# A change to a kernel

A Trainium2 kernel in raw Bass. Each change is traced through the code before it is run; then its result is given, and at the end why.

## The inputs

From the reference program:

~~~python
kernel_name = 'mk_cond_seq_d4_seqx_r4_a5e1bf'
~~~

The reference program's inputs, by name, type and shape:

~~~text
x: float32 [8, 512, 256]
cond_256: float32 [8, 64]
L0_cond_norm_w: float32 [256, 64]
L0_cond_up_w: float32 [2048, 256]
L0_cond_down_w: float32 [256, 1024]
L1_cond_Wd: float32 [128, 256]
L1_cond_bd: float32 [128]
L1_cond_Wu: float32 [256, 128]
L1_cond_bu: float32 [256]
L1_cond_Wdd: float32 [32768, 64]
L1_cond_bdd: float32 [32768]
L1_cond_Wdu: float32 [32768, 64]
L1_cond_bdu: float32 [32768]
L2_cond_attn_gamma_w: float32 [256, 64]
L2_cond_attn_beta_w: float32 [256, 64]
L2_cond_W_q: float32 [256, 256]
L2_cond_W_k: float32 [256, 256]
L2_cond_W_v: float32 [256, 256]
L2_cond_W_o: float32 [256, 256]
L2_cond_attn_alpha_w: float32 [256, 64]
L2_cond_ffn_gamma_w: float32 [256, 64]
L2_cond_ffn_beta_w: float32 [256, 64]
L2_cond_gate_w: float32 [1024, 256]
L2_cond_hidden_w: float32 [1024, 256]
L2_cond_out_w: float32 [256, 1024]
L2_cond_out_b: float32 [256]
L2_cond_ffn_alpha_w: float32 [256, 64]
L3_cond_weight: float32 [256]
L3_cond_bias: float32 [256]
L3_cond_lin_w: float32 [256, 64]
L3_cond_lin_b: float32 [256]
~~~

## The kernel

This version passes the check below. Parts that the changes do not touch are left out, as marked.

~~~python
from contextlib import ExitStack
import concourse.bass as bass
from concourse import mybir
F32 = mybir.dt.float32
F32R = mybir.dt.float32r
BF16 = mybir.dt.bfloat16
ACT = mybir.ActivationFunctionType
ALU = mybir.AluOpType
AX = mybir.AxisListType.X
P = 128
NB, L, D = 8, 512, 256
KD = D // P
C = 64
FF = 1024
KF = FF // P
BN = 128
NH, DH = 16, 16
GH = 4
# ... lines 19 to 26 left out
STORES = 2
# ... lines 28 to 33 left out
(C_NORM, C_GA, C_BA, C_AA, C_GF, C_BF, C_AF, C_LIN) = range(8)
# ... lines 35 to 45 left out
def build(nc, x, xT, condT, cond_w, vec, up_wT, down_wT, gen_w, gen_base, gen_bias,
          wqT, wkT, wvT, woT, gate_wT, hid_wT, out_wT, outT):
    ctx = ExitStack()
    with ctx:
        names = [0]
        def sb(c, name, shape, dt=F32):
            names[0] += 1
            return c.enter_context(nc.sbuf_tensor(f"{name}_{names[0]}", shape, dt))
        def pb(c, name, shape, dt=F32):
# ... lines 55 to 58 left out
        xres = sb(ctx, "xres", [P, NB, KD, L])
        gen = sb(ctx, "gen", [P, NB, 512])
        cv = sb(ctx, "cv", [P, 8, KD, NB])
        vecs = sb(ctx, "vecs", [P, 6, KD])
        c3 = sb(ctx, "c3", [P, KD, NB])
        w2 = sb(ctx, "w2", [P, KD])
        afob = sb(ctx, "afob", [P, KD, NB])
        mean_w = sb(ctx, "mean_w", [P, P])
        eps6 = sb(ctx, "eps6", [P, 1])
        eps5 = sb(ctx, "eps5", [P, 1])
# ... lines 69 to 85 left out
def all_stages(nc, ctx, sb, pb, sem, x, xT, condT, cond_w, vec, up_wT, down_wT,
# ... lines 87 to 89 left out
    with ctx:
# ... lines 91 to 114 left out
        def at(name, shape, dtype=F32):
            size = 2 if dtype == BF16 else 4
            for n in shape[1:]:
                size *= n
            t = nc.alloc_sbuf_tensor_at(name, shape, dtype, offset=place[0])
            place[0] += size
            assert size % 32 == 0 and place[0] <= place[1]
            return t
# ... lines 123 to 127 left out
        down_raw = chunk[1][:].rearrange("p a b -> p (a b)")[:, 0:KF * D]
        gen_out = [at(f"gen_out{i}", [P, L]) for i in range(ROUNDS)]
        bias = at("bias", [P, 512])
        condw = at("condw", [C, 8, D])
        region(0, EARLY)
        w_hi = {n: at(f"w{n}_hi", [P, KD, D], F32R) for n in "qk"}
        w_lo = {n: at(f"w{n}_lo", [P, KD, D], F32R) for n in "qk"}
# ... lines 135 to 148 left out
        raw_w = [at(f"{n}_raw", [P, KD * FF]) for n in ("gate", "hid", "out")]
# ... lines 150 to 153 left out
        out_lo = at("out_lo", [P, KF, D], F32R)
# ... lines 155 to 165 left out
        qT = at("qT", [P, KF, P], BF16)
        dq = at("dq", [P, KF, D], BF16)
        x1 = at("x1", [P, D])
        sq = at("sq", [P, D])
# ... lines 170 to 184 left out
        out_hi0 = at("out_hi0", [P, KF // 2, D], F32R)
        region(EARLY + RING + half_ring, half_ring)
        ffn_lo[0] = at("ffn_lo0", [P, KD, L], F32R)
        out_hi1 = at("out_hi1", [P, KF // 2, D], F32R)
        out_hi = (out_hi0, out_hi1)
        region(EARLY + 2 * RING, GH * KT * L * 4)
        ffn_hi[1] = at("ffn_hi1", [P, KD, L], F32R)
# ... lines 192 to 198 stand in the diff
        rstd = at("rstd", [P, L])
        silu = [shared[:, n * L:(n + 1) * L] for n in range(2)]
        p_f = shared[:, 2 * L:3 * L]
        region(EARLY + 2 * RING + GH * KT * L * 4, EARLY + LATE - (EARLY + 2 * RING + GH * KT * L * 4))
        vaug = at("vaug", [P, KT, NH, DH + 1])
        oaug = [at(f"oaug{i}", [P, L]) for i in range(2)]
        opk = at("opk", [P, KD, L])
        with ExitStack() as banks:
            gate_ps = pb(banks, "gate_ps", [P, FF])
            val_ps = pb(banks, "val_ps", [P, FF])
            qT_ps = pb(banks, "qT_ps", [P, KF, P], BF16)
# ... lines 210 to 214 left out
        av_ps = pb(ctx, "av_ps", [P, L])
        misc = pb(ctx, "misc_ps", [P, L])
        fgate_ps = [mx_ps[n][:] for n in range(2)]
        fhid_ps = [st_ps[n][:, 0] for n in range(2)]
        fout_ps = [st_ps[n][:, 1] for n in range(2)]
        A = {n: sem(ctx, "a_" + n) for n in (
            "up0_loaded up1_loaded up2_loaded up3_loaded down_loaded norm_loaded small_loaded cond_zeroed cond_loaded xT0_loaded xT1_loaded x0_loaded xT_loaded x_loaded "
            "chunk0_loaded chunk1_loaded base_loaded consts ident up_hi up_lo down_abs wsum wq_chain down_q "
            "cond_ps cv cvx c3 sq_chain ssq r0sq r0 xs_f xs_hi xs gate_done gelu val_done h qchain q "
            "qT_ps qT down x1 x1T_ps x1T gen_zeroed gen_ps gen gen0_stored gen1_stored gen_loaded gend basev").split()}
        S = {n: sem(ctx, "b_" + n) for n in (
            "wv av_zeroed minus vaug_ones raw_hi raw_lo setup "
            "x1_hi x1_lo g_hi g_lo l1d_ps dn_f dn_hi dn_lo l1u_ps x2 sqa addA suma_ps lna rn "
            "t h h_hi h_lo qk_ps qk_hi qk_lo qk0_out qk1_out v_ps vtmp vaug "
            "mx_zeroed mx_ready mx_free mT m_hi m_lo max_out "
            "st_ready exp av_step oaug oden0_out oden1_out opk0_in opk1_in dens_in lnd rcp rec_out den_in on on_hi on_lo op_ps x3 "
            "sqf addF sumf_ps lnf rf").split()}
        ring = [sem(ctx, f"b_ring{g}_loaded") for g in range(NG)]
# ... lines 233 to 239 stand in the diff
            return slice(c, c + 512)
        def round_of(n):
            return divmod(n - 2, ROUNDS) if 2 <= n < 2 + NCHUNK * ROUNDS else None
        def flags(j):
            return (j, 0 <= j + 1 < NB, 0 <= j < NB, 0 <= j - 1 < NB, 0 <= j - 2 < NB)
        def opening(step):
            order = [(j, i) for j in (-1, 0) for i in range(NH)]
# ... lines 247 to 252 left out
        def iterations(eng):
            for j in (1, 2):
                yield flags(j)
            with eng.Fori(3, NB - 1) as j:
                yield (j, True, True, True, True)
            for j in (NB - 1, NB):
                yield flags(j)
        def wait(eng, name, count):
            if not (isinstance(count, int) and count <= 0):
                eng.wait_ge(S[name], count)
        def wait_apart(eng, name, count, held):
            if isinstance(count, int):
# ... lines 265 to 268 left out
        def one(ap, i):
            return ap[:, bass.ds(i, 1)]
        def x_of(b, k):
            return one(xres, b)[:, :, k].rearrange("p a t -> p (a t)")
        def x_all(b):
            return one(xres, b).rearrange("p a k t -> p (a k) t")
# ... lines 275 to 281 left out
        def normalise_heads(engine, eng, f):
            wait(eng, "den_in", 32 * (f + 1))
            for par in range(2):
                eng.wait_ge(S[f"opk{par}_in"], 128 * (f + 1))
            engine.tensor_tensor(opk[:], opk[:], hf[:], ALU.mult).then_inc(S["on"], 1)
        def low_heads(engine, eng, f):
            wait(eng, "on_hi", f + 1)
            engine.tensor_tensor(m_lo[:], opk[:], m_hi[:].bitcast(F32), ALU.subtract).then_inc(S["on_lo"], 1)
        ALL_SCORES = KT * NH * NB
        ALL_STEPS = 4 * NG * NB
        def batches(eng):
            yield 0, 0, True, False
            yield 1, 1, True, True
            with eng.Fori(1, NB // 2 - 1) as pair:
                for par in range(2):
# ... lines 297 to 303 stand in the diff
        PIECES = [(0, 0), (0, 1), (1, 0), (1, 1), (2, 0), (2, 1)]
        def piece(n, half):
            raw = raw_w[n][:].rearrange("p (k n) -> p k n", k=KF if n == 2 else KD)
            if n == 2:
                rows = slice(half * KF // 2, (half + 1) * KF // 2)
                return raw[:, rows], out_hi[half][:], out_lo[:, rows]
            c = slice(half * FF // 2, (half + 1) * FF // 2)
# ... lines 311 to 314 left out
        def _(sp):
            sp.dma_start(xres[:, 0], xT[0].rearrange("(k p) t -> p k t", p=P)).then_inc(A["xT0_loaded"], 16)
# ... lines 317 to 321 left out
            sp.dma_start(down_raw.rearrange("p (k n) -> p k n", k=KF),
                         down_wT.rearrange("(k p) n -> p k n", p=P)).then_inc(A["down_loaded"], 16)
            for b in range(1, NB):
                sp.dma_start(xres[:, b], xT[b].rearrange("(k p) t -> p k t", p=P)) \
# ... lines 326 to 328 left out
            sp.dma_start(bias[:], gen_bias).then_inc(A["base_loaded"], 16)
# ... lines 330 to 344 left out
            def load_ring(b, g):
                if isinstance(b, int) and b == 0:
# ... lines 347 to 349 left out
                for par in range(2):
                    sp.wait_ge(S[f"qk{par}_out"], 16 * 2 * STORES * (b + 1))
                for dram, dst in ((qo_dram, qring), (ko_dram, kring)):
                    heads = dram[bass.ds(b, 1), g * GH:(g + 1) * GH, :, :].rearrange(
# ... lines 354 to 356 left out
            def store_max(b, g):
                wait(sp, "m_lo", NG * b + g + 1)
                for part in range(MPARTS):
                    sp.dma_start(max_dram[bass.ds(b, 1), g, part].rearrange("a r n q -> (a n) r q"),
                                 mparts[:, part].bitcast(F32)).then_inc(S["max_out"], 16)
            def load_max(b, g):
                wait(sp, "max_out", 16 * MPARTS * (NG * b + g + 1))
                rows = max_dram[bass.ds(b, 1), g].rearrange("a m (s r) n q -> (a m) s (r n q)", r=GH // 2 * KT)
# ... lines 365 to 368 left out
            def store_parts(p, m):
                wait(sp, "qk_lo", 4 * p + m + 1)
                dram = (qo_dram, ko_dram)[m // 2]
                rows = dram[bass.ds(p, 1), (m % 2) * 8:(m % 2) * 8 + 8, :, :].rearrange(
                    "a h (d s) q -> (a h d) s q", s=SLOTS)
                hi, lo = stage[m % 2][:, 0:1, :], stage[m % 2][:, 1:2, :]
                pair = stage[m % 2][:, 0:2, :] if m // 2 else hi.broadcast_to([P, 2, L])
                for slots, src in ((slice(0, 2), pair), (slice(2, 3), hi if m // 2 else lo)):
                    sp.dma_start(rows[:, slots, :], src.bitcast(F32)).then_inc(S[f"qk{m % 2}_out"], 16)
            def store_heads(b, g):
# ... lines 379 to 381 left out
                sp.dma_start(den_dram[bass.ds(b, 1), GH * g:GH * (g + 1), :].rearrange("a h q -> (a h) q"),
                             oaug[g % 2][DH:DH + 97:32, :]).then_inc(S[f"oden{g % 2}_out"], 16)
# ... lines 384 to 387 left out
            def spread_sums(f, p):
                if p is not None:
                    wait_apart(sp, "v_ps", 2 * (p + 1), (S["raw_lo"], 3))
# ... lines 391 to 393 left out
                for k in range(KD):
                    src = rec_dram[bass.ds(f, 1), 8 * k:8 * k + 8, :].rearrange("a h q -> (a h) q")
                    sp.dma_start(hf[:, k], src.unsqueeze(1).broadcast_to([8, DH, L])).then_inc(S["den_in"], 16)
            def compact(dram, f):
                return dram[bass.ds(f, 1)].rearrange("a h (r c) -> (a h r) c", c=NH * L // P)
            def gather_sums(f):
                for half in range(2):
                    wait_apart(sp, f"oden{half}_out", 16 * NG // 2 * (f + 1), (S["raw_lo"], 3))
# ... lines 402 to 412 left out
            def step(j, has_a, has_p, has_b, has_f, i):
# ... lines 414 to 430 left out
                if i == 7 and has_p:
                    load_ring(p, 0)
                    if isinstance(j, int) and j == 0:
# ... lines 434 to 438 left out
                if i == 10 and has_b:
                    store_heads(b, 0)
                if i == 11 and has_p:
                    load_ring(p, 2)
                if i == 11 and has_b:
                    store_heads(b, 1)
                if i == 13 and has_p:
# ... lines 446 to 465 stand in the diff
                if ends:
# ... lines 467 to 473 stand in the diff
            nc.gpsimd.memset(ones[:], 1.0).then_inc(A["consts"], 1)
            nc.gpsimd.memset(mean_w[:], 1.0 / D).then_inc(A["consts"], 1)
            nc.gpsimd.memset(eps6[:], 1e-6).then_inc(A["consts"], 1)
            nc.gpsimd.memset(eps5[:], 1e-5).then_inc(A["consts"], 1)
            nc.gpsimd.memset(ident[:], 0.0).then_inc(A["ident"], 1)
            nc.gpsimd.memset(ident_b[:], 0.0).then_inc(A["ident"], 1)
            pool.wait_ge(A["ident"], 2)
# ... lines 481 to 486 left out
            def sub(out, a, b):
                return nc.gpsimd.tensor_tensor(out, a, b, ALU.subtract)
# ... lines 489 to 494 left out
            def step(j, has_a, has_p, has_b, has_f, i):
# ... lines 496 to 500 left out
                if isinstance(j, int) and j == 1 and i == 0:
# ... lines 502 to 511 left out
                if i == 5 and has_a:
                    wait(pool, "x1_hi", a + 1)
                    sub(m_lo[:], x_all(a), m_hi[:].bitcast(F32)).then_inc(S["x1_lo"], 1)
# ... lines 515 to 521 left out
                if i == 12 and has_a:
                    wait(pool, "sqa", a + 1)
                    nc.gpsimd.tensor_tensor(tmp[:], hf[:, 0], hf[:, 1], ALU.add).then_inc(S["addA"], 1)
                if i == 14 and has_f:
# ... lines 526 to 528 left out
                    nc.gpsimd.tensor_tensor(tmp[:], hf[:, 0], hf[:, 1], ALU.add).then_inc(S["addF"], 1)
# ... lines 530 to 532 left out
                if i == NH - 1 and has_a:
# ... lines 534 to 536 left out
                    for k in range(KD):
                        nc.gpsimd.tensor_tensor(hf[:, k], x_of(a, k), rn[:], ALU.mult).then_inc(S["t"], 1)
            for n, w in enumerate("qko"):
# ... lines 540 to 545 left out
            for turn in iterations(pool):
                for i in range(NH):
                    step(*turn, i)
# ... lines 549 to 551 left out
        def _(act):
# ... lines 553 to 558 left out
            def copy_cond(m0, m1):
                nc.scalar.activation(cv[:, m0:m1].rearrange("p m k b -> p (m k b)"),
                                     gen_ps[:, m0 * KD * NB:m1 * KD * NB], ACT.Copy).then_inc(A["cv"], 1)
# ... lines 562 to 571 left out
            def roots(n0, n1):
                act.wait_ge(A["sq_chain"], n1)
                act.wait_ge(A["consts"], 4)
                nc.scalar.activation(rms[:, n0:n1], ssq[:, n0:n1], ACT.Sqrt,
                                     bias=eps6[:], scale=1.0 / D).then_inc(A["r0sq"], 1)
# ... lines 577 to 587 left out
            def later_condition():
                act.wait_ge(A["cond_ps"], 2)
                copy_cond(1, 8)
                act.wait_ge(A["cv"], 2)
# ... lines 592 to 623 left out
            def evac_heads(b, g):
                wait(act, "av_step", 4 * (NG * b + g + 1))
                wait(act, f"opk{g % 2}_in", 64 * (2 * b + g // 2))
                wait(act, f"oden{g % 2}_out", 16 * (2 * b + g // 2))
                copy(oaug[g % 2][:], av_ps[:]).then_inc(S["oaug"], 1)
            def log_mean(out, ps, ready, count, name):
                wait(act, ready, count)
                nc.scalar.activation(out, ps, ACT.Ln, bias=eps6[:]).then_inc(S[name], 1)
            def root(out, count, ln_name, name):
                wait_apart(act, ln_name, count, (S["raw_hi"], 3))
                nc.scalar.activation(out, out, ACT.Exp, scale=-0.5).then_inc(S[name], 1)
            def step(j, has_a, has_p, has_b, has_f, i):
                a, p, b, f = j + 1, j, j - 1, j - 2
                if i == 0 and has_p:
                    for k in range(KD):
                        wait(act, "t", KD * p + k + 1)
                        nc.scalar.activation(hf[:, k], hf[:, k], ACT.Identity,
                                             scale=cv[:, C_GA, k, bass.ds(p, 1)],
                                             bias=cv[:, C_BA, k, bass.ds(p, 1)]).then_inc(S["h"], 1)
                if 2 <= i < 6 and has_p:
# ... lines 644 to 647 left out
                    wait(act, f"qk{m % 2}_out", 16 * STORES * (2 * p + m // 2))
                    copy(stage[m % 2][:, 0], misc[:]).then_inc(S["qk_hi"], 1)
                if i == 5 and has_a:
                    wait(act, "qk_ps", 4 * a)
                    copy(m_hi[:], x_all(a)).then_inc(S["x1_hi"], 1)
                if i in (6, 7) and has_p:
                    u = i - 6
                    wait(act, "v_ps", 2 * p + u + 1)
                    wait(act, "vaug", KT * p)
                    copy(vtmp[:, 2 * u:2 * u + 2].rearrange("p t n -> p (t n)"), misc[:]).then_inc(S["vtmp"], 1)
                if i == 8 and has_a:
# ... lines 659 to 662 left out
                    if has_p:
                        wait(act, "qk0_out", 16 * STORES * 2 * (p + 1))
# ... lines 665 to 675 left out
                if has_b:
# ... lines 677 to 682 left out
                    for half in range(2):
                        wait(act, "st_ready", 2 * h + half + 1)
                        nc.scalar.activation(pbuf[g % 2][:, i % GH, 2 * half:2 * half + 2], st_ps[half][:],
                                             ACT.Exp, scale=float(DH) ** -0.5).then_inc(S["exp"], 1)
                if i == 5 and has_f:
                    wait_apart(act, "dens_in", 16 * (f + 1), (S["raw_hi"], 3))
                    nc.scalar.activation(dens[:], dens[:], ACT.Ln).then_inc(S["lnd"], 1)
                    wait_apart(act, "lnd", f + 1, (S["raw_hi"], 3))
                    nc.scalar.activation(dens[:], dens[:], ACT.Exp, scale=-1.0).then_inc(S["rcp"], 1)
# ... lines 692 to 695 left out
                if i == 1 and has_a:
                    act.wait_ge(A["gend"], a + 1 if isinstance(a, int) else NB)
# ... lines 698 to 701 left out
                if i == 11 and has_a:
# ... lines 703 to 705 left out
                    nc.scalar.activation(hf[:], x_all(a), ACT.Square).then_inc(S["sqa"], 1)
                if i == 13 and has_f:
# ... lines 708 to 710 left out
                    nc.scalar.activation(hf[:], x_all(f), ACT.Square).then_inc(S["sqf"], 1)
# ... lines 712 to 716 left out
            for i in range(NB // 2):
                first, last = i == 0, i == NB // 2 - 1
                for c in range(2):
                    for t in range(KT):
# ... lines 721 to 732 left out
                        nc.scalar.activation(gelu[:], gate_ps[:], ACT.Gelu,
                                             scale=r0[:, bass.ds(n, 1)]).then_inc(A["gelu"], 1)
# ... lines 735 to 747 left out
                        if n == 18:
                            high_weights("qk")
# ... lines 750 to 763 left out
            for turn in iterations(act):
                for i in range(NH):
                    step(*turn, i)
            for b, par, makes, ends in batches(act):
                for f in range(KF):
                    n = KF * b + f
                    if makes:
                        wait_ffn(act, "gate_done", n + 1)
                        wait_ffn(act, "pf", n - 1)
# ... lines 773 to 801 stand in the diff
                if isinstance(b, int):
                    if b < 2:
                        dve.wait_ge(A[f"xT{b}_loaded"], 16)
                    else:
                        dve.wait_ge(A["xT_loaded"], 16 * (NB - 2))
                if not (isinstance(b, int) and b == 0):
                    dve.wait_ge(A["xs_hi"], b)
                    dve.wait_ge(A["xs"], b)
                for k in range(KD):
                    ins = nc.vector.tensor_scalar(
                        xs_f[:, k], xres[:, bass.ds(b, 1), k].rearrange("p a t -> p (a t)"),
                        cv[:, C_NORM, k, bass.ds(b, 1)], None, ALU.mult)
                ins.then_inc(A["xs_f"], 1)
            def low_x(b, par):
                dve.wait_ge(A["xs_hi"], b + 1)
                if not (isinstance(b, int) and b < 2):
                    dve.wait_ge(A["val_done"], 4 * (b - 1))
                nc.vector.tensor_tensor(xs_lo[par][:], xs_f[:], xs_hi[par][:].bitcast(F32),
                                        ALU.subtract).then_inc(A["xs"], 1)
            nc.vector.memset(gen_ps[:], 0.0).then_inc(A["gen_zeroed"], 1)
            dve.wait_ge(A["cv"], 1)
            nc.vector.tensor_scalar(cv[:, C_NORM], cv[:, C_NORM], 1.0, None, ALU.add).then_inc(A["c3"], 1)
            dve.wait_ge(A["c3"], 1)
            scaled_x(0)
            for n in range(4):
                dve.wait_ge(A["up_hi"], n + 1)
                nc.vector.tensor_tensor(up_lo[:, :, up_cols(n)], up_raw[:, :, up_cols(n)],
                                        up_hi[:, :, up_cols(n)].bitcast(F32), ALU.subtract).then_inc(A["up_lo"], 1)
# ... lines 830 to 835 left out
            nc.vector.tensor_reduce(wabs[:], down_raw, AX, ALU.add, apply_absolute_value=True) \
                .then_inc(A["down_abs"], 1)
            dve.wait_ge(A["wsum"], 1)
            nc.vector.tensor_scalar(wmean[:], gen_ps[:, 256:257], 1.0 / (D * FF), 1e-5, ALU.mult, ALU.max) \
# ... lines 840 to 842 left out
            nc.vector.tensor_scalar(wdq[:], wmean[:], 1.0 / 127.0, None, ALU.mult).then_inc(A["wq_chain"], 1)
            def quantise_down():
                dve.wait_ge(A["wq_chain"], 3)
                nc.vector.tensor_scalar(down_raw, down_raw, wrec[:], MAGIC, ALU.mult, ALU.add) \
                    .then_inc(A["wq_chain"], 1)
                dve.wait_ge(A["wq_chain"], 4)
                nc.vector.tensor_scalar(down_raw, down_raw, MAGIC, -1.0, ALU.subtract, ALU.max) \
# ... lines 850 to 853 left out
            def later_constants():
                dve.wait_ge(A["base_loaded"], 32)
                nc.vector.scalar_tensor_tensor(out=base[:], in0=bias[:], scalar=0.1, in1=base[:],
                                               op0=ALU.mult, op1=ALU.add).then_inc(A["basev"], 1)
                dve.wait_ge(A["basev"], 1)
                dve.wait_ge(A["cvx"], KD)
                nc.vector.tensor_tensor(w2[:], vecs[:, V_W], vecs[:, V_W], ALU.mult)
                for k in range(KD):
                    nc.vector.tensor_scalar(c3[:, k], tb[:, k], vecs[:, V_B, k:k + 1], vecs[:, V_W, k:k + 1],
                                            ALU.add, ALU.mult).then_inc(A["c3"], 1)
                    nc.vector.tensor_scalar(afob[:, k], cv[:, C_AF, k], vecs[:, V_OB, k:k + 1], None, ALU.mult)
                for k in range(KD):
                    dve.wait_ge(A["c3"], 2 + k)
                    nc.vector.tensor_scalar(c3[:, k], c3[:, k], vecs[:, V_B, k:k + 1], None, ALU.add)
            def residual(n, b, t):
                dve.wait_ge(A["down"], n + 1)
                if not (isinstance(n, int) and n == 0):
                    dve.wait_ge(A["x1T_ps"], n)
                nc.vector.scalar_tensor_tensor(
                    out=x1[:], in0=y_ps[:, 0:D], scalar=deq[:, t:t + 1],
                    in1=xtok[:, bass.ds(b, 1), t].rearrange("p a d -> p (a d)"),
                    op0=ALU.mult, op1=ALU.add).then_inc(A["x1"], 1)
            def generated(b):
                if b == 0:
                    dve.wait_ge(A["gen_loaded"], 32)
                nc.vector.scalar_tensor_tensor(out=gen[:, b], in0=gen[:, b], scalar=0.1, in1=base[:],
                                               op0=ALU.mult, op1=ALU.add).then_inc(A["gend"], 1)
# ... lines 881 to 885 left out
            def step(j, has_a, has_p, has_b, has_f, i):
# ... lines 887 to 897 left out
                if 2 <= i < 6 and has_p:
                    m = i - 2
                    wait(dve, "qk_hi", 4 * p + m + 1)
                    nc.vector.tensor_tensor(stage[m % 2][:, 1], misc[:], stage[m % 2][:, 0].bitcast(F32),
                                            ALU.subtract).then_inc(S["qk_lo"], 1)
                if i in (10, 11) and has_a:
                    k = i - 10
                    wait(dve, "l1u_ps", KD * a + k + 1)
                    nc.vector.scalar_tensor_tensor(out=x_of(a, k), in0=misc[:],
                                                   scalar=vecs[:, V_BU, k:k + 1], in1=x_of(a, k),
                                                   op0=ALU.add, op1=ALU.add).then_inc(S["x2"], 1)
                if i in (12, 13) and has_f:
                    k = i - 12
                    wait(dve, "op_ps", KD * f + k + 1)
                    nc.vector.scalar_tensor_tensor(out=x_of(f, k), in0=misc[:],
                                                   scalar=cv[:, C_AA, k, bass.ds(f, 1)], in1=x_of(f, k),
                                                   op0=ALU.mult, op1=ALU.add).then_inc(S["x3"], 1)
# ... lines 915 to 920 left out
            for i in range(NB // 2):
                first, last = i == 0, i == NB // 2 - 1
                for c in range(2):
                    for t in range(KT):
# ... lines 925 to 944 left out
                        nc.vector.tensor_scalar(deq[:, t:t + 1], amax[:], wdq[:], None, ALU.mult)
                        dve.wait_ge(A["qchain"], 5 * n + 3)
                        nc.vector.tensor_scalar(asc[:], arc[:], 127.0, None, ALU.mult).then_inc(A["qchain"], 1)
                        dve.wait_ge(A["qchain"], 5 * n + 4)
                        nc.vector.tensor_scalar(rnd[:], h[:], asc[:], MAGIC, ALU.mult, ALU.add) \
# ... lines 950 to 953 left out
                        nc.vector.tensor_scalar(q[:], rnd[:], MAGIC, 127.0, ALU.subtract, ALU.min) \
# ... lines 955 to 973 left out
            nc.vector.memset(av_ps[:], 0.0).then_inc(S["av_zeroed"], 1)
            def normalise(b, par, stage):
                if stage == 0:
                    wait(dve, "rf", b + 1)
                    for k in range(KD):
                        nc.vector.scalar_tensor_tensor(out=tn[:, k], in0=x_of(b, k),
                                                       scalar=cv[:, C_GF, k, bass.ds(b, 1)],
                                                       in1=gen[:, bass.ds(b, 1)].rearrange("p a n -> p (a n)"),
                                                       op0=ALU.mult, op1=ALU.mult).then_inc(F["t"], 1)
                if stage == 1:
                    for k in range(KD):
                        wait_ffn(dve, "t", KD * b + k + 1)
                        nc.vector.tensor_scalar(ffn_hi[par][:, k], tn[:, k], cv[:, C_BF, k, bass.ds(b, 1)], None,
                                                ALU.add).then_inc(F["h"], 1)
                if stage == 2:
                    for k in range(KD):
                        wait_ffn(dve, "h", 2 * KD * b + k + 1)
                        nc.vector.scalar_tensor_tensor(out=ffn_lo[par][:, k], in0=tn[:, k],
                                                       scalar=cv[:, C_BF, k, bass.ds(b, 1)],
                                                       in1=ffn_hi[par][:, k].bitcast(F32),
                                                       op0=ALU.add, op1=ALU.subtract).then_inc(F["h"], 1)
            def split_weights(n):
# ... lines 996 to 1000 left out
                dve.wait_ge(ffn_loaded[PIECES[n][0]], 16)
                nc.vector.tensor_copy(hi, src).then_inc(F["w_hi"], 1)
                wait_ffn(dve, "w_hi", n + 1)
                nc.vector.tensor_tensor(lo, src, hi.bitcast(F32), ALU.subtract).then_inc(F["w_lo"], 1)
            for turn in iterations(dve):
                for i in range(NH):
                    step(*turn, i)
                    if isinstance(turn[0], int) and turn[0] == NB:
                        if i in (9, 10, 11, 12):
                            split_weights(i - 9)
                        if i == 13:
                            wait(dve, "st_ready", 2 * (NH * (NB - 1) + GH * 3))
                            wait(dve, "vaug", KT * NB)
                            normalise(0, 0, 0)
                        if i == 14:
                            normalise(0, 0, 1)
                            normalise(0, 0, 2)
            for n in (4, 5):
                split_weights(n)
            for b, par, makes, ends in batches(dve):
                for f in range(KF):
                    n = KF * b + f
                    if isinstance(b, int) and (b, f) in DVE_LAST:
                        step(*ending, DVE_LAST[b, f])
                    if makes:
                        wait_ffn(dve, "hid_done", n + 1)
                        wait_ffn(dve, "silu", n + 1)
                        wait_ffn(dve, "p_lo", n)
                        nc.vector.tensor_tensor(p_f, fhid_ps[f % 2], silu[f % 2], ALU.mult) \
                            .then_inc(F["pf"], 1)
                        wait_ffn(dve, "p_hi", n + 1)
# ... lines 1032 to 1057 stand in the diff
                for m in range(m0, m1):
                    for k in range(KD):
                        o = (m * KD + k) * NB
                        ins = nc.tensor.matmul(gen_ps[:, o:o + NB], condw[:, m, k * P:(k + 1) * P],
                                               cond_diag[0:C, 0, :], start=True, stop=True)
                ins.then_inc(A["cond_ps"], 1)
            pe.wait_ge(A["norm_loaded"], 16)
# ... lines 1065 to 1067 left out
            def setup_products():
                pe.wait_ge(A["cv"], 1)
                pe.wait_ge(A["small_loaded"], 32)
                cond_products(1, 8)
                pe.wait_ge(A["cv"], 2)
# ... lines 1073 to 1076 left out
            def up(ps, col, par, t, split=None):
                for half in range(2):
                    if split is not None:
                        pe.wait_ge(A["up_lo"], split + half)
                    o = col + half * 512
                    steps = [(k, a, w) for k in range(KD)
                             for a, w in hi_lo_passes((xs_hi[par], xs_lo[par]), (up_hi, up_lo))]
                    for s, (k, a, w) in enumerate(steps):
                        ins = nc.tensor.matmul(ps[:, half * 512:(half + 1) * 512],
                                               a[:, k, t * P:(t + 1) * P], w[:, k, o:o + 512],
                                               start=s == 0, stop=s == len(steps) - 1)
                return ins
            def down(n):
                pe.wait_ge(A["qT"], n + 1)
                if not (isinstance(n, int) and n == 0):
                    pe.wait_ge(A["x1"], n)
                for k in range(KF):
                    ins = nc.tensor.matmul(y_ps[:, 0:D], qT[:, k], dq[:, k], start=k == 0, stop=k == KF - 1)
                ins.then_inc(A["down"], 1)
            def transpose_q(n):
                pe.wait_ge(A["q"], n + 1)
                if not (isinstance(n, int) and n == 0):
                    pe.wait_ge(A["qT"], n)
                for k in range(KF):
                    ins = nc.tensor.transpose(qT_ps[:, k], q[:, k * P:(k + 1) * P], ident_b[:])
                ins.then_inc(A["qT_ps"], 1)
            def transpose_x1(n):
                pe.wait_ge(A["x1"], n + 1)
                if not (isinstance(n, int) and n == 0):
                    pe.wait_ge(A["x1T"], n)
                for k in range(KD):
                    ins = nc.tensor.transpose(x1T_ps[:, k, 0:P], x1[:, k * P:(k + 1) * P], ident[:])
                ins.then_inc(A["x1T_ps"], 1)
            def generate(cc, r, c):
                if r == 0:
                    pe.wait_ge(A[f"chunk{c}_loaded"], 16 * (cc // 2 + 1))
                if isinstance(cc, int) and cc == 0 and r == 0:
# ... lines 1114 to 1116 left out
                for ct in range(4):
                    ins = nc.tensor.matmul(gen_ps[32 * ct:32 * ct + 2 * NB, :],
                                           cond_diag[:].rearrange("p a b -> p (a b)"), chunk[c][:, 4 * r + ct],
                                           start=True, stop=True)
                ins.then_inc(A["gen_ps"], 1)
# ... lines 1122 to 1126 left out
            def product(out, stat, mov, ks):
                steps = [(k, s, m) for k in ks for s, m in hi_lo_passes(stat, mov)]
                for n, (k, s, m) in enumerate(steps):
                    ins = nc.tensor.matmul(out, s(k), m(k), start=n == 0, stop=n == len(steps) - 1)
                return ins
# ... lines 1132 to 1141 left out
            def step(j, has_a, has_p, has_b, has_f, i):
                a, p, b, f = j + 1, j, j - 1, j - 2
                if i == 0 and not isinstance(j, int):
# ... lines 1145 to 1168 left out
                def weigh_values():
# ... lines 1170 to 1177 left out
                    for c in range(GH):
                        ins = nc.tensor.matmul(av_ps[32 * c:32 * c + DH + 1, :], vaug[:, kt, GH * vg + c, :],
                                               pbuf[vg % 2][:, c, kt, :], start=kt == 0, stop=kt == KT - 1)
                    ins.then_inc(S["av_step"], 1)
                for half in range(2):
                    if has_b:
                        wait(pe, "exp", 2 * (NH * b + i) + half - 1)
                    for kt in (2 * half, 2 * half + 1):
                        if has_b:
                            g, r = i // GH, i % 2 * HALF
                            ins = nc.tensor.matmul(st_ps[half][:, kt % 2],
# ... lines 1189 to 1192 left out
                    if has_b:
                        ins.then_inc(S["st_ready"], 1)
                    if half == 0 and has_av:
                        weigh_values()
                if 1 <= i < 5 and has_p:
# ... lines 1198 to 1207 left out
                    for k in range(KD):
                        ins = nc.tensor.matmul(misc[:], w_hi[n][:, k, o:o + P], m_lo[:, k],
                                               start=False, stop=k == KD - 1)
                    ins.then_inc(S["qk_ps"], 1)
                if i in (5, 6) and has_p:
                    take_misc("vtmp", 2 * p + i - 5 + 1)
                    for t in range(2):
                        kt = 2 * (i - 5) + t
                        for k in range(KD):
                            ins = nc.tensor.matmul(misc[:, t * D:(t + 1) * D], hf[:, k, kt * P:(kt + 1) * P],
                                                   wv[:, k], start=k == 0, stop=k == KD - 1)
                    ins.then_inc(S["v_ps"], 1)
# ... lines 1220 to 1232 left out
                if i in (11, 12) and has_f:
# ... lines 1234 to 1236 left out
                    product(misc[:], (cut(w_hi["o"], k0 * P, P), cut(w_lo["o"], k0 * P, P)), moving, range(KD)) \
                        .then_inc(S["op_ps"], 1)
                if i == 13 and has_a:
                    take_misc("lna", a + 1)
                    wait(pe, "addA", a + 1)
                    nc.tensor.matmul(misc[:], mean_w[:], tmp[:], start=True, stop=True).then_inc(S["suma_ps"], 1)
                if i == 14 and has_f:
                    take_misc("lnf", f + 1)
                    wait(pe, "addF", f + 1)
                    nc.tensor.matmul(misc[:], mean_w[:], tmp[:], start=True, stop=True).then_inc(S["sumf_ps"], 1)
# ... lines 1247 to 1289 left out
            for turn in iterations(pe):
                for i in range(NH):
                    step(*turn, i)
            def ffn_product(out, stat, mov, ks, first=True, last=True):
                steps = [(k, s, m) for k in ks for s, m in hi_lo_passes(stat, mov)]
                for n, (k, s, m) in enumerate(steps):
                    ins = nc.tensor.matmul(out, s(k), m(k), start=first and n == 0, stop=last and n == len(steps) - 1)
                return ins
            def gate(b, f, rows):
                n = KF * b + f
                if isinstance(b, int) and n == 0:
# ... lines 1301 to 1305 left out
                ffn_product(fgate_ps[f % 2], (lambda k: gate_hi[:, k, f * P:(f + 1) * P],
                                              lambda k: gate_lo[:, k, f * P:(f + 1) * P]),
                            rows, range(KD)).then_inc(F["gate_done"], 1)
# ... lines 1309 to 1314 left out
            for b, par, makes, ends in batches(pe):
                rows = (lambda k: ffn_hi[par][:, k], lambda k: ffn_lo[par][:, k])
                for f in range(KF):
                    n = KF * b + f
                    if makes and not (isinstance(b, int) and n < 2):
                        gate(b, f, rows)
                    if isinstance(b, int) and (b, f) in PE_LAST:
                        for i in PE_LAST[b, f]:
                            step(*ending, i)
                    if makes:
                        wait_ffn(pe, "pf", n - 1)
# ... lines 1326 to 1337 stand in the diff
                        g = (f - 1) % KF
                        wait_ffn(pe, "p_lo", n)
# ... lines 1340 to 1352 stand in the diff
    from concourse.bass_utils import run_bass_kernel_spmd
    a = {n: np.asarray(v) for n, v in inputs.items()}
    t = lambda w: np.ascontiguousarray(w.T)
    fm = lambda v: v.reshape(KD, P).T
    bd = np.zeros((P, KD), np.float32)
    bd[:, 0] = a["L1_cond_bd"]
    vec = np.stack([bd, fm(a["L1_cond_bu"]), fm(a["L2_cond_out_b"]), fm(a["L3_cond_weight"]),
# ... lines 1360 to 1366 left out
    def both(wd, wu):
        return np.concatenate([wd.reshape(BN, KD, P).transpose(2, 1, 0).reshape(P, KD * BN),
                               wu.reshape(D, BN).T], axis=1)
    arrays = {
        "x": a["x"], "xT": a["x"].transpose(0, 2, 1), "condT": t(a["cond_256"]), "cond_w": cond_w, "vec": vec,
        "up_wT": t(a["L0_cond_up_w"]), "down_wT": t(a["L0_cond_down_w"]),
        "gen_w": gen_w, "gen_base": both(a["L1_cond_Wd"], a["L1_cond_Wu"]),
        "gen_bias": both(a["L1_cond_bdd"], a["L1_cond_bdu"]),
# ... lines 1375 to 1380 left out
    args = [nc.dram_tensor(f"in_{n}", v.shape, mybir.dt.from_np(v.dtype), kind="ExternalInput").ap()
            for n, v in arrays.items()]
    outT = nc.dram_tensor("outT", (NB, D, L), F32, kind="ExternalOutput").ap()
    build(nc, *args, outT)
    r = run_bass_kernel_spmd(nc, [{f"in_{n}": v for n, v in arrays.items()}], core_ids=[0])
    return np.ascontiguousarray(np.asarray(r.results[0]["outT"]).transpose(0, 2, 1))
~~~

## The check

Each version is built for the chip and then run in the instruction-level simulator with its race detector on. The run must end, and the outputs must be finite and agree with the reference within bounds. A version can fail by a data race, a semaphore race, a deadlock, NaN or inf, wrong values, a read of memory that it has not written, or a refusal by the build. The simulator fills memory that was never written with NaN and refuses most reads of bytes that still belong to an earlier tile. The race detector takes semaphore waits and drains, with what follows from them, as order. Queue order serves between TensorE's matmuls and transposes, except in the row-tile case below; on another engine it does not order a compute instruction's write after an earlier compute instruction's read, whatever the distance. It also counts as data races, when nothing orders them, two engines on one PSUM bank and 32-partition quadrant, reads included; two matmuls from different row tiles of one tiling mode into one bank and quadrant; and two Pool instructions in which different Q7 cores both read or both write the same 16 partitions, the cores being counted from each operand's start partition. A wait on an engine's compute instruction covers its earlier compute instructions. Most reads of SBUF or PSUM bytes last written under another tensor's name are refused, padding included.

## Change 1, to the kernel above

~~~diff
--- before.py
+++ after.py
@@ -192,7 +192,6 @@
         ffn_lo[1] = at("ffn_lo1", [P, KD, L], F32R)
         p_hi = [at(f"p_hi{i}", [P, L], F32R) for i in range(2)]
         p_lo = [at(f"p_lo{i}", [P, L], F32R) for i in range(2)]
-        y = at("y", [P, KD, L])
         d = at("d", [P, KD, L])
         fsq = at("fsq", [P, KD, L])
         xsum = at("xsum", [P, L])
@@ -233,7 +232,7 @@
         mrow = [sem(ctx, f"b_mrow{g}_loaded") for g in range(NG)]
         F = {n: sem(ctx, "c_" + n) for n in (
             "w_hi w_lo t h gate_done silu hid_done pf p_hi p_lo out_step "
-            "y x4 xsum mean d sq sqsum var ln rstd e fin stored").split()}
+            "xb x4 xsum mean d sq sqsum var ln rstd e fin stored").split()}
         block = ctx.enter_context(nc.Block())
         def up_cols(n):
             c = (n + 2) % 4 * 512
@@ -297,7 +296,9 @@
                     yield 2 * pair + par, par, True, True
             yield NB - 2, 0, True, True
             yield NB - 1, 1, True, True
-            yield NB, 0, False, True
+        halves = [(hh, slice(hh * L // 2, (hh + 1) * L // 2)) for hh in range(2)]
+        def both(ap):
+            return ap.unsqueeze(1).broadcast_to([P, KD, ap.shape[1]])
         def wait_ffn(eng, name, count):
             if not (isinstance(count, int) and count <= 0):
                 eng.wait_ge(F[name], count)
@@ -446,20 +447,21 @@
                     store_max(p, 0)
                 if i == 14 and has_p:
                     load_max(p, 0)
-            def load_ffn_weights():
-                wait(sp, "v_ps", 2 * NB)
-                for par in range(2):
-                    sp.wait_ge(S[f"qk{par}_out"], 16 * 2 * STORES * NB)
-                wait(sp, "t", KD * NB)
-                for n, w in enumerate(ffn_weights):
-                    sp.dma_start(raw_w[n][:].rearrange("p (k n) -> p k n", n=w.shape[1]),
-                                 w.rearrange("(k p) n -> p k n", p=P)).then_inc(ffn_loaded[n], 16)
+            def load_ffn_weights(n):
+                if n == 0:
+                    wait(sp, "v_ps", 2 * NB)
+                    for par in range(2):
+                        sp.wait_ge(S[f"qk{par}_out"], 16 * 2 * STORES * NB)
+                    wait(sp, "t", KD * NB)
+                w = ffn_weights[n]
+                sp.dma_start(raw_w[n][:].rearrange("p (k n) -> p k n", n=w.shape[1]),
+                             w.rearrange("(k p) n -> p k n", p=P)).then_inc(ffn_loaded[n], 16)
             opening(step)(0, NH - 1)
             for turn in iterations(sp):
                 for i in range(NH):
                     step(*turn, i)
-                    if i == 4 and isinstance(turn[0], int) and turn[0] == NB:
-                        load_ffn_weights()
+                    if i in (2, 7, 10) and isinstance(turn[0], int) and turn[0] == NB:
+                        load_ffn_weights((2, 7, 10).index(i))
             for i in range(NH):
                 step(*ending, i)
             for b, par, makes, ends in batches(sp):
@@ -467,7 +469,11 @@
                     sp.wait_ge(F["fin"], KD * b)
                     sp.dma_start(outT[bass.ds(b - 1, 1)].rearrange("a (k p) t -> p (a k) t", p=P), x_all(b - 1)) \
                         .then_inc(F["stored"], 16)
-            sp.wait_ge(F["stored"], 16 * NB)
+            for hh, cs in halves:
+                sp.wait_ge(F["fin"], KD * (NB + hh))
+                sp.dma_start(outT[NB - 1].rearrange("(k p) t -> p k t", p=P)[:, :, cs], xres[:, NB - 1, :, cs]) \
+                    .then_inc(F["stored"], 16)
+            sp.wait_ge(F["stored"], 16 * (NB + 1))
         @block.gpsimd
         def _(pool):
             nc.gpsimd.memset(cond_diag[:], 0.0).then_inc(A["cond_zeroed"], 1)
@@ -773,29 +779,41 @@
                         nc.scalar.activation(silu[f % 2], fgate_ps[f % 2], ACT.Silu).then_inc(F["silu"], 1)
                     if isinstance(b, int) and (b, f) in ACT_LAST:
                         step(*ending, ACT_LAST[b, f])
+                    if f == 3 and ends:
+                        wait_ffn(act, "d", b)
+                        nc.scalar.activation(fsq[:], d[:], ACT.Square).then_inc(F["sq"], 1)
                     if makes:
                         wait_ffn(act, "pf", n + 1)
                         wait_ffn(act, "out_step", n - 1)
                         nc.scalar.activation(p_hi[f % 2][:], p_f, ACT.Copy).then_inc(F["p_hi"], 1)
-                    if f == 0 and ends:
-                        wait_ffn(act, "out_step", n)
+                    if f == 2 and makes:
                         for k in range(KD):
-                            nc.scalar.activation(y[:, k], fout_ps[k], ACT.Identity,
-                                                 scale=cv[:, C_AF, k, bass.ds(b - 1, 1)],
-                                                 bias=afob[:, k, bass.ds(b - 1, 1)]).then_inc(F["y"], 1)
+                            wait_ffn(act, "t", KD * b + k + 1)
+                            nc.scalar.activation(x_of(b, k), x_of(b, k), ACT.Identity,
+                                                 bias=afob[:, k, bass.ds(b, 1)]).then_inc(F["xb"], 1)
                     if f == 4 and ends:
-                        wait_ffn(act, "d", KD * b)
-                        nc.scalar.activation(fsq[:], d[:], ACT.Square).then_inc(F["sq"], 1)
-                    if f == 5 and ends:
                         wait_ffn(act, "var", b)
                         nc.scalar.activation(rstd[:], av_ps[:], ACT.Ln, bias=eps5[:]).then_inc(F["ln"], 1)
                         wait_ffn(act, "ln", b)
                         nc.scalar.activation(rstd[:], rstd[:], ACT.Exp, scale=-0.5).then_inc(F["rstd"], 1)
-                    if f == 7 and ends:
+                    if f == 6 and ends:
+                        wait_ffn(act, "e", b)
                         for k in range(KD):
-                            wait_ffn(act, "e", KD * (b - 1) + k + 1)
                             nc.scalar.activation(x_of(b - 1, k), d[:, k], ACT.Identity, scale=w2[:, k:k + 1],
                                                  bias=c3[:, k, bass.ds(b - 1, 1)]).then_inc(F["fin"], 1)
+            for hh, cs in halves:
+                wait_ffn(act, "d", NB + hh)
+                nc.scalar.activation(fsq[:, :, cs], d[:, :, cs], ACT.Square).then_inc(F["sq"], 1)
+            for hh, cs in halves:
+                wait_ffn(act, "var", NB + hh)
+                nc.scalar.activation(rstd[:, cs], av_ps[:, cs], ACT.Ln, bias=eps5[:]).then_inc(F["ln"], 1)
+                wait_ffn(act, "ln", NB + hh)
+                nc.scalar.activation(rstd[:, cs], rstd[:, cs], ACT.Exp, scale=-0.5).then_inc(F["rstd"], 1)
+            for hh, cs in halves:
+                wait_ffn(act, "e", NB + hh)
+                for k in range(KD):
+                    nc.scalar.activation(xres[:, NB - 1, k, cs], d[:, k, cs], ACT.Identity, scale=w2[:, k:k + 1],
+                                         bias=c3[:, k, NB - 1:NB]).then_inc(F["fin"], 1)
         @block.vector
         def _(dve):
             def scaled_x(b):
@@ -1032,26 +1050,50 @@
                         wait_ffn(dve, "pf", n + 1)
                         nc.vector.tensor_tensor(p_lo[f % 2][:], p_f, p_hi[f % 2][:].bitcast(F32), ALU.subtract) \
                             .then_inc(F["p_lo"], 1)
+                    if f == 0 and ends:
+                        wait_ffn(dve, "out_step", n)
+                        for k in range(KD):
+                            wait_ffn(dve, "xb", KD * (b - 1) + k + 1)
+                            nc.vector.scalar_tensor_tensor(out=x_of(b - 1, k), in0=fout_ps[k],
+                                                           scalar=cv[:, C_AF, k, bass.ds(b - 1, 1)],
+                                                           in1=x_of(b - 1, k), op0=ALU.mult, op1=ALU.add) \
+                                .then_inc(F["x4"], 1)
                     if f == 1 and ends:
-                        wait_ffn(dve, "y", KD * b)
-                        nc.vector.tensor_tensor(x_all(b - 1), x_all(b - 1), y[:], ALU.add).then_inc(F["x4"], 1)
-                        wait_ffn(dve, "x4", b)
+                        wait_ffn(dve, "x4", KD * b)
                         nc.vector.tensor_tensor(xsum[:], x_of(b - 1, 0), x_of(b - 1, 1), ALU.add) \
                             .then_inc(F["xsum"], 1)
+                    if f == 2 and ends:
+                        wait_ffn(dve, "mean", b)
+                        nc.vector.tensor_tensor(d[:], x_all(b - 1), both(av_ps[:]), ALU.subtract).then_inc(F["d"], 1)
                     if f == 3 and ends:
-                        wait_ffn(dve, "mean", b)
-                        for k in range(KD):
-                            nc.vector.tensor_tensor(d[:, k], x_of(b - 1, k), av_ps[:], ALU.subtract) \
-                                .then_inc(F["d"], 1)
-                    if f == 4 and ends:
                         wait_ffn(dve, "sq", b)
                         nc.vector.tensor_tensor(xsum[:], fsq[:, 0], fsq[:, 1], ALU.add).then_inc(F["sqsum"], 1)
-                    if f == 6 and ends:
+                    if f == 5 and ends:
                         wait_ffn(dve, "rstd", b)
-                        for k in range(KD):
-                            nc.vector.tensor_tensor(d[:, k], d[:, k], rstd[:], ALU.mult).then_inc(F["e"], 1)
-                    if makes and f in (4, 5, 6) and not (isinstance(b, int) and b == NB - 1):
-                        normalise(b + 1, 1 - par, f - 4)
+                        nc.vector.tensor_tensor(d[:], d[:], both(rstd[:]), ALU.mult).then_inc(F["e"], 1)
+                    if f in (1, 3, 5) and not (isinstance(b, int) and b == NB - 1):
+                        normalise(b + 1, 1 - par, f // 2)
+            for hh, cs in halves:
+                wait_ffn(dve, "out_step", KF * NB + hh)
+                for k in range(KD):
+                    wait_ffn(dve, "xb", KD * (NB - 1) + k + 1)
+                    nc.vector.scalar_tensor_tensor(out=xres[:, NB - 1, k, cs], in0=fout_ps[k][:, cs],
+                                                   scalar=cv[:, C_AF, k, NB - 1:NB],
+                                                   in1=xres[:, NB - 1, k, cs], op0=ALU.mult, op1=ALU.add) \
+                        .then_inc(F["x4"], 1)
+                wait_ffn(dve, "x4", KD * (NB + hh))
+                nc.vector.tensor_tensor(xsum[:, cs], xres[:, NB - 1, 0, cs], xres[:, NB - 1, 1, cs], ALU.add) \
+                    .then_inc(F["xsum"], 1)
+            for hh, cs in halves:
+                wait_ffn(dve, "mean", NB + hh)
+                nc.vector.tensor_tensor(d[:, :, cs], xres[:, NB - 1, :, cs], both(av_ps[:, cs]), ALU.subtract) \
+                    .then_inc(F["d"], 1)
+            for hh, cs in halves:
+                wait_ffn(dve, "sq", NB + hh)
+                nc.vector.tensor_tensor(xsum[:, cs], fsq[:, 0, cs], fsq[:, 1, cs], ALU.add).then_inc(F["sqsum"], 1)
+            for hh, cs in halves:
+                wait_ffn(dve, "rstd", NB + hh)
+                nc.vector.tensor_tensor(d[:, :, cs], d[:, :, cs], both(rstd[:, cs]), ALU.mult).then_inc(F["e"], 1)
         @block.tensor
         def _(pe):
             def cond_products(m0, m1):
@@ -1326,12 +1368,12 @@
                         ffn_product(fhid_ps[f % 2], (lambda k: hid_hi[:, k, f * P:(f + 1) * P],
                                                    lambda k: hid_lo[:, k, f * P:(f + 1) * P]),
                                 rows, range(KD)).then_inc(F["hid_done"], 1)
-                    if f == 3 and ends:
+                    if f == 2 and ends:
                         if isinstance(b, int) and b == 1:
                             wait(pe, "oaug", NG * NB)
                         wait_ffn(pe, "xsum", b)
                         nc.tensor.matmul(av_ps[:], mean_w[:], xsum[:], start=True, stop=True).then_inc(F["mean"], 1)
-                    if f == 5 and ends:
+                    if f == 4 and ends:
                         wait_ffn(pe, "sqsum", b)
                         nc.tensor.matmul(av_ps[:], mean_w[:], xsum[:], start=True, stop=True).then_inc(F["var"], 1)
                     if makes and f or ends and not f:
@@ -1340,13 +1382,26 @@
                         if isinstance(b, int) and b == 0 and g in (0, KF // 2):
                             wait_ffn(pe, "w_lo", 5 if g == 0 else 6)
                         if f == 1:
-                            wait_ffn(pe, "y", KD * b)
+                            wait_ffn(pe, "x4", KD * b)
                         for k in range(KD):
                             ins = ffn_product(fout_ps[k], (lambda _: out_hi[2 * g // KF][:, g % (KF // 2), k * P:(k + 1) * P],
                                                          lambda _: out_lo[:, g, k * P:(k + 1) * P]),
                                           (lambda _: p_hi[g % 2][:], lambda _: p_lo[g % 2][:]), range(1),
                                           g == 0, g == KF - 1)
                         ins.then_inc(F["out_step"], 1)
+            wait_ffn(pe, "p_lo", KF * NB)
+            for hh, cs in halves:
+                for k in range(KD):
+                    ins = ffn_product(fout_ps[k][:, cs], (lambda _: out_hi[1][:, KF // 2 - 1, k * P:(k + 1) * P],
+                                                          lambda _: out_lo[:, KF - 1, k * P:(k + 1) * P]),
+                                      (lambda _: p_hi[1][:, cs], lambda _: p_lo[1][:, cs]), range(1), False, hh == 1)
+                ins.then_inc(F["out_step"], 1)
+            for hh, cs in halves:
+                wait_ffn(pe, "xsum", NB + hh)
+                nc.tensor.matmul(av_ps[:, cs], mean_w[:], xsum[:, cs], start=True, stop=True).then_inc(F["mean"], 1)
+            for hh, cs in halves:
+                wait_ffn(pe, "sqsum", NB + hh)
+                nc.tensor.matmul(av_ps[:, cs], mean_w[:], xsum[:, cs], start=True, stop=True).then_inc(F["var"], 1)
 def kernel(**inputs):
     import numpy as np
     from concourse import bacc
~~~

### Trace

**Step 1. The hunks in order.**
1. The SBUF tensor `y` is removed; later `at` offsets in that region move down by 4096 bytes.
2. Semaphore `y` is replaced by `xb`.
3. `batches` loses the trip `NB, 0, False, True`; helpers `halves` (columns 0:256 and 256:512) and `both` (broadcast over KD) are added.
4. SP: `load_ffn_weights` becomes three loads at i = 2, 7, 10 of turn NB; its waits stay on n = 0 only.
5. SP: batch 7 is stored in two halves, waiting on `fin`; the final `stored` count is 16·9.
6. ACT: Square moves to f = 3, Ln/Exp to f = 4, the final affine to f = 6; a new in-place bias on `x_of(b, k)` increments `xb`; a tail in halves touches `fsq`, `rstd`, `av_ps`, `xres`.
7. DVE: a new `scalar_tensor_tensor` reads `fout_ps[k]` and increments `x4` twice per batch; `d` and `e` count once per batch; `normalise` moves to f = 1, 3, 5; a tail in halves reads `fout_ps[k][:, cs]` and `av_ps[:, cs]`.
8. PE: mean moves to f = 2, var to f = 4; the wait on `y` becomes one on `x4`; a tail in halves writes `fout_ps[k][:, cs]` and `av_ps[:, cs]`.

**Step 2. Hunks 1 to 3.** The region shrinks, so the assert in `at` holds. The diff removes each printed use of `y[...]` and `F["y"]`. `batches` yields b = 0, 1, then 2..5 from `Fori(1, 3)`, then 6, 7. The work of the dropped trip b = 8 must reappear in the tails, checked in steps 4 and 6.

**Step 3. Weight loads.** SP blocks at n = 0 on `v_ps` ≥ 16, `qk{par}_out` and `t` ≥ 16. Loads 1 and 2 are issued later by the same sequencer, so those waits precede them too. In turn NB the flags are has_a false and has_p false, so the three counts were produced in turn 7, and waiting at i = 2 needs nothing from turn 8. SP waits that lay between i = 2 and i = 4, and that may have protected the bytes under `raw_w[0]`, are in lines left out. `split_weights` at DVE i = 9..12 waits on `ffn_loaded[0]` and `[1]`, issued at SP i = 2 and 7; pieces 4 and 5 come after the loop and need the load at i = 10. No cycle appears in the printed lines.

**Step 4. Counts in the loop.**
- `out_step`: b = 0 gives 7 (f = 1..7), b = 1..7 give 8 each, total 63. At b, f = 0 the count becomes 8b, which DVE's `wait_ffn(dve, "out_step", n)` asks for. The tail adds 64 and 65, matching `KF * NB + hh`.
- `x4`: 2 per ending trip, 14 after b = 7; the tail gives 16 and 18, matching `KD * (NB + hh)`.
- `xsum`, `mean`, `d`, `sq`, `sqsum`, `var`, `ln`, `rstd`, `e`: 1 per ending trip, 7 after the loop, then 8 and 9.
- `fin`: 14 after the loop, then 16 and 18, as SP waits.
- `stored`: 7 + 2 stores give 144 = 16·9.
- `xb`: 2 per batch, 16 in all; the waits for batch b−1 are 2(b−1)+1 and +2, and in the tail 15 and 16.

All waits are reachable.

**Step 5. New loop accesses.**
Does the bias write to `x_of(b, k)` overtake the read in `normalise` stage 0? `wait_ffn(act, "t", KD * b + k + 1)` waits on that very instruction, which closes it.

Does PE restart `fout_ps` before DVE has read it? At f = 1 `wait_ffn(pe, "x4", KD * b)` stands ahead of the g = 0 products.

Does the DVE read of `st_ps[k][:, 1]` share a bank with a PE write to `fhid_ps` = `st_ps[n][:, 0]`? Each slice is 512 fp32, one 2 KiB bank, so they are different banks. The operand is legal: one PSUM tensor input, an SBUF pointer scalar and an SBUF `in1`.

`av_ps` in the loop: mean(b) waits on `xsum` b, which DVE issues after its `rstd` wait of trip b−1, so ACT's Ln read has finished. Var(b) waits on `sqsum` b, which follows `sq`, which follows `d`, so DVE's read has finished.

The write of `d` in trip b against ACT's read at f = 6 of trip b−1: DVE's `p_hi` wait at f = 7 of trip b−1 covers ACT's earlier instructions.

Stage 0 of `normalise(b + 1)` overwrites `tn` at f = 1, after stage 2 read it at f = 5 of the previous trip. DVE waits on its own `pf` increment in between, and that wait covers the earlier read. At b = 0, `normalise(1, 1, 0)` at f = 1 waits on `rf` ≥ 2, produced long before. The values agree: (x + afob) + cv·fout equals x + (cv·fout + afob).

**Step 6. The tail on `fout_ps`.** PE waits on `p_lo` ≥ 64 and then issues, with no further wait:
- hh = 0: matmuls into `fout_ps[0][:, 0:256]` and `fout_ps[1][:, 0:256]`, then `out_step` = 64;
- hh = 1: matmuls into `fout_ps[0][:, 256:512]` and `fout_ps[1][:, 256:512]`, then `out_step` = 65.

DVE at hh = 0 runs `wait_ffn(dve, "out_step", KF * NB + hh)` with count 64, then reads `fout_ps[0][:, 0:256]` and `fout_ps[1][:, 0:256]`.

Is that read ordered against PE's hh = 1 writes? The read waits for 64 only, and the hh = 1 matmuls complete at 65. In the other direction, the loop `for hh, cs in halves:` on PE holds no wait on `x4`; PE's next wait is `xsum` ≥ 8, after both halves are issued. The `xb` waits concern ACT increments made at b = 7, f = 2 and add no order.

Both halves lie in the bank of `st_ps[k][:, 1]`, on all 128 partitions. The Trainium skill, page "PSUM — Partial Sum Buffer", states that two engines on one bank and quadrant collide even at disjoint columns, and that guarding must go by bank rather than address. The check counts this pair as a data race. No order exists on any schedule.

The accumulation itself is sound: `first` is False and the bits were set by g = 0..6.

**Step 7. The tail on `av_ps`.** `av_ps` is [128, 512] fp32, one bank. DVE's `d` for hh = 0 waits on `mean` ≥ 8 and reads `av_ps[:, 0:256]`, while PE's mean for hh = 1 waits only on `xsum` ≥ 9 and writes `av_ps[:, 256:512]`. That pair is unordered in the same bank. Var for hh = 0 waits on `sqsum` ≥ 8, which covers both `d` reads on DVE. ACT's Ln for hh = 0 waits on `var` ≥ 8 while var for hh = 1 waits only on `sqsum` ≥ 9, a third unordered pair. The SBUF accesses of the tail are column-disjoint between halves and chained by the counts of step 4.

**Step 8. Forecast.** Counts close, no deadlock shows and the values agree. The first fault met in the printed lines is step 6: DVE's read of `fout_ps[k][:, 0:256]` after `out_step` = 64 against PE's writes to columns 256:512 of the same bank. The `av_ps` pairs of step 7 follow it and are of the same kind. The version is expected to fail as a data race by PSUM bank conflict.

Verdict before the run: it fails with a data race (chance of passing: 5 in 100).

### Result

The version failed with a data race.

~~~text
PsumBankConflict: PSUM bank conflict (core 0): DVE READ(st_ps0_42) and the earlier PE WRITE(st_ps0_42) both use PSUM bank 3, partitions 0-31, and nothing orders them: the earlier instruction is PE instruction #4594 and engine DVE is only synchronized with PE instructions through #4591.
Prior Instruction I-11053 :  PE Matmult out=[dt.float32@st_ps0_42_set+768:[[1024, 128], [1, 256]]] in=[dt.float32r@p_hi1_107_set+256:[[512, 128], [1, 256]], dt.float32r@out_hi1_103_set+768:[[1024, 128], [1, 128]]] start_tensor_calc=False stop_tensor_calc=True tile_size=(128, 128) tile_position=(0, 0) 
Current Instruction I-5916 : DVE TensorScalarPtr wait:S[c_xb]>=15 out=[dt.float32@xres_1_set+7168:[[8192, 128], [1, 256]]] in=[dt.float32@st_ps0_42_set+512:[[1024, 128], [1, 256]], dt.float32@cv_3_set+103:[[128, 128], [1, 1]], dt.float32@xres_1_set+7168:[[8192, 128], [1, 256]]] op0=AluOpType.mult reverse0=False op1=AluOpType.add reverse1=False apply_transpose=False is_tensor_scalar_addr=False is_scalar_tensor_tensor=True is_tensor_tensor_scan=False negate_second_output=False  update:S[c_x4]++1
~~~

## Trying a fix

Step 6 found this: PE #4594 writes st_ps0 columns 256:512, DVE reads 0:256, ordered only through #4591. DVE has to wait for `out_step` 65, since both halves accumulate in one bank. Step 7's `av_ps` pairs need a bank per half; `misc` is free.

~~~diff
--- before.py
+++ after.py
@@ -298,4 +298,5 @@
             yield NB - 1, 1, True, True
         halves = [(hh, slice(hh * L // 2, (hh + 1) * L // 2)) for hh in range(2)]
+        half_ps = (av_ps, misc)
         def both(ap):
             return ap.unsqueeze(1).broadcast_to([P, KD, ap.shape[1]])
@@ -807,5 +808,5 @@
             for hh, cs in halves:
                 wait_ffn(act, "var", NB + hh)
-                nc.scalar.activation(rstd[:, cs], av_ps[:, cs], ACT.Ln, bias=eps5[:]).then_inc(F["ln"], 1)
+                nc.scalar.activation(rstd[:, cs], half_ps[hh][:, cs], ACT.Ln, bias=eps5[:]).then_inc(F["ln"], 1)
                 wait_ffn(act, "ln", NB + hh)
                 nc.scalar.activation(rstd[:, cs], rstd[:, cs], ACT.Exp, scale=-0.5).then_inc(F["rstd"], 1)
@@ -1075,5 +1076,5 @@
                         normalise(b + 1, 1 - par, f // 2)
             for hh, cs in halves:
-                wait_ffn(dve, "out_step", KF * NB + hh)
+                wait_ffn(dve, "out_step", KF * NB + 1)
                 for k in range(KD):
                     wait_ffn(dve, "xb", KD * (NB - 1) + k + 1)
@@ -1087,5 +1088,5 @@
             for hh, cs in halves:
                 wait_ffn(dve, "mean", NB + hh)
-                nc.vector.tensor_tensor(d[:, :, cs], xres[:, NB - 1, :, cs], both(av_ps[:, cs]), ALU.subtract) \
+                nc.vector.tensor_tensor(d[:, :, cs], xres[:, NB - 1, :, cs], both(half_ps[hh][:, cs]), ALU.subtract) \
                     .then_inc(F["d"], 1)
             for hh, cs in halves:
@@ -1399,8 +1400,8 @@
             for hh, cs in halves:
                 wait_ffn(pe, "xsum", NB + hh)
-                nc.tensor.matmul(av_ps[:, cs], mean_w[:], xsum[:, cs], start=True, stop=True).then_inc(F["mean"], 1)
+                nc.tensor.matmul(half_ps[hh][:, cs], mean_w[:], xsum[:, cs], start=True, stop=True).then_inc(F["mean"], 1)
             for hh, cs in halves:
                 wait_ffn(pe, "sqsum", NB + hh)
-                nc.tensor.matmul(av_ps[:, cs], mean_w[:], xsum[:, cs], start=True, stop=True).then_inc(F["var"], 1)
+                nc.tensor.matmul(half_ps[hh][:, cs], mean_w[:], xsum[:, cs], start=True, stop=True).then_inc(F["var"], 1)
 def kernel(**inputs):
     import numpy as np
~~~

Count 65 is posted by the last matmul into both `fout_ps` banks and needs nothing that DVE issues after its wait for 65, so no cycle arises. Each half of the mean and variance then has its own bank, with write, read, write, read chained by counts. Earlier `misc` readers lie before `rf` 8 or before `p_hi` 64, which `p_lo` 64 covers. The remaining risk is a tail fault that the first conflict hid, such as the handling of the unclosed first-half accumulation. Chance of passing: 87 in 100.

The patched version passed the check.

The pass confirms that with the wait at 65 and one bank per half the check finds no fault; the patched version was not run on a chip. The patch cures the fault and gives up only the overlap of the first `fout_ps` read with the second-half products. For step 7's `av_ps` pairs "need a bank per half" is too strong: PE waits on the readers would also order them. The `misc` hunks were not tested alone, and `misc` being free rested partly on left-out lines.

## Why change 1 failed

The rule that decides the case is from the Trainium skill, page "PSUM — Partial Sum Buffer": two engines on one bank and quadrant collide even at disjoint columns. On a chip an overlap in time raises `PSUM_COLLISION` and reads can return wrong data (not run). Before the change, `fout_ps[k]` was read only after `out_step` covered full-width products, and PE's next write there waited on `y`, which counts those reads.

The trace in hindsight. Step 6 decided it, with the pair, the counts 64 and 65 and the rule that the message reports.

Step 3 has one false statement, without effect on the outcome: "the three counts were produced in turn 7". `S["t"]` is incremented under `i == NH - 1 and has_a`, and `has_a` last holds in turn 6, so `t` reaches 16 there.

Steps 5 and 6 assumed the left-out shape of `st_ps`; the message's row of 1024 elements confirms two 512-column slices. Step 3's doubt about left-out SP waits is eased in the simulator only: the patched version leaves those loads alone and passes. Step 7's pairs were never run without the fault of step 6, so no message confirms them.

To carry over. When a tail is split into column halves to overlap TensorE with a reader, check whether both halves of each PSUM tensor lie in one 2 KiB bank. If they do, the reader of the first half must wait for the writes of the second, or, where the first half's accumulation is already closed, those writes for that read, or the halves need separate banks.
